# A change to a kernel

A Trainium2 kernel in raw Bass. Each change is traced through the code before it is run; then its result is given, and at the end why.

## The inputs

From the reference program:

~~~python
kernel_name = 'mk_decoder_preln_d2_seqx_r8_99a5a8'
~~~

The reference program's inputs, by name, type and shape:

~~~text
x: float32 [4, 256, 256]
ctx_2048: float32 [4, 256, 256]
itok_BxS_13_99985: int32 [4, 256]
L0_attn_Wqkv: float32 [256, 768]
L0_attn_Wo: float32 [256, 256]
L0_ffn_Wg: float32 [16, 256]
L0_ffn_W1: float32 [16, 176, 256]
L0_ffn_W3: float32 [16, 176, 256]
L0_ffn_W2: float32 [16, 256, 176]
L0_ffn_Ws1: float32 [352, 256]
L0_ffn_Ws3: float32 [352, 256]
L0_ffn_Ws2: float32 [256, 352]
L1_attn_w_qkv: float32 [768, 256]
L1_attn_w_proj: float32 [256, 256]
L1_ffn_w_gate: float32 [1024, 256]
L1_ffn_w_up: float32 [1024, 256]
L1_ffn_w_down: float32 [256, 1024]
L1_ffn_ln_weight: float32 [1024]
~~~

## The kernel

This version passes the check below. Parts that the changes do not touch are left out, as marked.

~~~python
from contextlib import ExitStack
import numpy as np
import concourse.bass as bass
from concourse import mybir
ALU = mybir.AluOpType
ACT = mybir.ActivationFunctionType
AX = mybir.AxisListType
F32 = mybir.dt.float32
F16 = mybir.dt.float16
BF16 = mybir.dt.bfloat16
I32 = mybir.dt.int32
U32 = mybir.dt.uint32
RADD = bass.bass_isa.ReduceOp.add
RMAX = bass.bass_isa.ReduceOp.max
P = 128
B, S, D = 4, 256, 256
T = B * S
KT = D // P
JT = S // P
# ... lines 20 to 59 left out
def is_mixed(it):
    return 2 <= it < ITS
W_COLS = KT * MOE_PAD
W_SLICE = W_COLS // B
HASH_ROW = 64
TERN = 2048
def max_bank(it, n):
    return 2 if is_mixed(it - 1) else MAX_BANKS[n % 3]
def exp_bank(it, n):
    return 2 if is_mixed(it) else 2 + 2 * (n % 2)
def back_bank(it):
    return 0 if is_mixed(it) else 1
# ... lines 72 to 79 left out
def constants():
# ... lines 81 to 86 left out
    th = np.outer(np.arange(S, dtype=np.float32), inv).astype(np.float32)
    cos, sin = np.cos(th).astype(np.float32), np.sin(th).astype(np.float32)
    c[:, C_COS:C_COS + 32] = np.repeat(cos, 2, axis=1).reshape(JT, P, HD).transpose(1, 0, 2).reshape(P, 32)
    s2 = np.stack([-sin, sin], axis=-1).reshape(S, HD)
# ... lines 91 to 107 left out
        self.sem, self.per = sem, per
    def at(self, turn, k):
        return turn * self.per + k
def decoder(nc, x, tok, w0, wg, ctxT, w1, w3, w2, tern, lnw, const, ident16, sel0, sel1, out):
    ctx = ExitStack()
    with ctx:
        cursor = [-(-nc.sbuf_base // 32) * 32]
        def sb(name, shape, dt, at=None):
# ... lines 116 to 126 left out
        id16 = sb("id16", [P, P], F16)
# ... lines 128 to 153 left out
        yah = sb("yah", [P, 3, KT, S], F16)
        yal = sb("yal", [P, 3, KT, S], F16)
        qTs, kTs = zip(*[(sb(f"qT{n}", [P, H // 2, S], F16), sb(f"kT{n}", [P, H // 2, S], F16)) for n in range(2)])
# ... lines 157 to 167 left out
        yTh = sb("yTh", [P, KT, S], F16)
        yTl = sb("yTl", [P, KT, S], F16)
# ... lines 170 to 178 left out
        mT = sb("mT", [P, S], BF16)
        oTs = sb("oTs", [P, 2, S], F32)
# ... lines 181 to 207 left out
        ctk = sb("ctk", [P, JT, P], F16)
        cT = sb("cT", [HASH_ROW + E1, T], F16)
# ... lines 210 to 244 left out
        fyT = sb("fyT", [P, 2, KT, S], F16, at=w_at + 45376)
        ps = ctx.enter_context(nc.psum_tensor("ps", [P, 8, 512], F32))
        def bank16(n, dt=F16):
            return ps[:, n, :].bitcast(dt)
# ... lines 249 to 289 left out
        st_a = sig("st_a", 2)
        st_d = sig("st_d", 2)
        s_max = sig("s_max", 6)
        mx_ok = sig("mx_ok", 12)
# ... lines 294 to 312 left out
        ctk_ok = sig("ctk_ok")
        lg_ex = sig("lg_ex")
        cw_T = sig("cw_T")
        cw_ok = sig("cw_ok")
# ... lines 317 to 347 left out
        for it in range(ITS):
# ... lines 349 to 353 left out
        for it in range(ITS):
# ... lines 355 to 358 left out
        for it in range(ITS):
# ... lines 360 to 363 left out
        def _(sp):
# ... lines 365 to 367 left out
            sp.dma_start(id16[:, :], ident16).then_inc(d_c.sem, 16)
# ... lines 369 to 393 left out
        def _(g):
# ... lines 395 to 441 left out
            g.memset(ctk[:, :, :], 1.0).then_inc(k_pool.sem, 1)
# ... lines 443 to 501 left out
        def _(pe):
            def turn32(src, ready, value, bank=7):
                pe.wait_ge(ready, value)
                for kt in range(KT):
                    for j in range(JT):
                        mm = pe.transpose(ps[:, bank, kt * S + j * P:kt * S + (j + 1) * P],
                                          src[:, j, kt * P:(kt + 1) * P], ident)
                mm.then_inc(fT.sem, 1)
            def turn16(src, ready, value):
                pe.wait_ge(ready.sem, value)
                for kt in range(KT):
                    for j in range(JT):
                        mm = pe.transpose(bank16(7)[:, kt * S + j * P:kt * S + (j + 1) * P],
                                          src[:, j, kt * P:(kt + 1) * P], id16[:, :])
# ... lines 516 to 522 left out
            def unit(n):
                first = 8 * (n // 3)
                return ([first + 2 * i for i in range(4)], P) if n % 3 == 0 else \
                       ([first + 4 * (n % 3 - 1) + 2 * i for i in range(2)], S)
            def stack(it, u):
                if u == 0:
                    pe.wait_ge(qk_st.sem, qk_st.at(it, 2))
                    pe.wait_ge(v_ok.sem, v_ok.at(it, 2))
                if u == 2:
                    pe.wait_ge(st_a.sem, st_a.at(it, 1))
                if u == 3:
                    pe.wait_ge(st_d.sem, st_d.at(it, 1))
                src = (qst, kst)[u % 2]
                for pair in range(4):
                    for j in range(JT):
                        h = 8 * (u // 2) + 2 * pair
                        mm = pe.transpose(bank16(6 + u % 2)[:, pair * S + j * P:pair * S + (j + 1) * P],
                                          src[:, j, h:h + 2, :].rearrange("p h c -> p (h c)"), id16[:, :])
                mm.then_inc(st_T.sem, 1)
            def scores_max(it, n):
                if it == ITS:
                    return
                qT, kT = qTs[it % 2], kTs[it % 2]
                if n % 3 == 0:
                    pe.wait_ge(st_a.sem, st_a.at(it, n // 3 + 1))
                    pe.wait_ge(st_d.sem, st_d.at(it, n // 3 + 1))
                if is_mixed(it - 1):
                    if n == 0:
                        pe.wait_ge(p_ok.sem, p_ok.at(it - 1, 12))
                    else:
                        pe.wait_ge(mx_ok.sem, mx_ok.at(it, 2 * n))
                elif n >= 3:
                    pe.wait_ge(mx_ok.sem, mx_ok.at(it, 2 * (n - 3) + 2))
                elif n < 2 and it:
                    pe.wait_ge(p_ok.sem, p_ok.at(it - 1, 10 + 2 * n))
                elif n == 2 and it:
                    pe.wait_ge(o_ok.sem, o_ok.at(it - 1, 2))
                tiles, width = unit(n)
                qt = 0 if n % 3 == 0 else 1
                first = max_bank(it, n)
                for par in range(2):
                    bank = ps[:, first + par, :].rearrange("p (h k) -> p h k", k=width)
                    pe.matmul(bank[:, :, width - P:width], idb[:, :], mask_qk[:, 0:len(tiles), :],
                              start=True, stop=False, skip_group_check=True)
                for i, h in enumerate(tiles):
                    for par in range(2):
                        r = 64 * par
                        mm = pe.matmul(ps[:, first + par, i * width:(i + 1) * width],
                                       qT[r:r + 48, h // 2, qt * P:(qt + 1) * P], kT[r:r + 48, h // 2, 0:width],
                                       start=False, stop=True, skip_group_check=True)
# ... lines 573 to 578 stand in the diff
                mm.then_inc(m_T.sem, 1)
            def scores_exp(it, n):
                qT, kT = qTs[it % 2], kTs[it % 2]
                back_by = 1 if is_mixed(it) else 2
                if n == 0:
                    pe.wait_ge(m_ok.sem, m_ok.at(it, 1))
                if n >= back_by:
                    pe.wait_ge(p_ok.sem, p_ok.at(it, 2 * (n - back_by) + 2))
                tiles, width = unit(n)
                kt, q0 = (1, P) if n % 3 == 0 else (0, 0)
                first = exp_bank(it, n)
                for par in range(2):
                    bank = ps[:, first + par, :].rearrange("p (h q) -> p h q", q=width)
                    pe.matmul(bank[:, :, 0:P], idb[:, :], mask_kq[:, 0:len(tiles), :],
                              start=True, stop=False, skip_group_check=True)
                for i, h in enumerate(tiles):
                    for part in range(2):
                        for par in range(2):
                            r = 64 * par
                            dst = ps[:, first + par, i * width:(i + 1) * width]
                            if part == 0:
                                pe.matmul(dst, selh[r:r + 48, h + par, :], mT[r:r + 48, q0:S],
                                          start=False, stop=False, skip_group_check=True)
                            else:
                                mm = pe.matmul(dst, kT[r:r + 48, h // 2, kt * P:(kt + 1) * P],
                                               qT[r:r + 48, h // 2, q0:S], start=False, stop=True, skip_group_check=True)
                mm.then_inc(s_exp.sem, 1)
            def values(it, grp):
                vt = vts[it % 2]
                at = (grp % 2) * S
                pe.wait_ge(p_ok.sem, p_ok.at(it, 6 * (grp // 2) + 4 + 2 * (grp % 2)))
                if grp == 0 and is_mixed(it) and it <= B:
                    pe.wait_ge(lg_d.sem, it)
                if grp == 2:
                    pe.wait_ge(oT_ok.sem, oT_ok.at(it, 1))
                    if is_mixed(it):
                        pe.wait_ge(o_ok.sem, o_ok.at(it, 1))
                for c in range(4):
                    pe.matmul(ps[32 * c:32 * c + 32, 0, at:at + S], vt[:, 0, 4 * grp + c, :],
                              pk0[:, grp % 2, c % 2, (c // 2) * S:(c // 2 + 1) * S],
                              start=True, stop=False, tile_position=(0, 32 * c), skip_group_check=True)
                for c in range(4):
                    i = 2 * (grp % 2) + c // 2
                    mm = pe.matmul(ps[32 * c:32 * c + 32, 0, at + P:at + S], vt[:, 1, 4 * grp + c, :],
                                   pk1[grp // 2][:, c % 2, i * P:(i + 1) * P],
                                   start=False, stop=True, tile_position=(0, 32 * c), skip_group_check=True)
                mm.then_inc(av_ok.sem, 1)
            def back(it, h):
                pe.wait_ge(oT_ok.sem, oT_ok.at(it, h + 1))
                if h:
                    pe.wait_ge(o_ok.sem, o_ok.at(it, 1))
                elif not is_mixed(it) and it:
                    pe.wait_ge(lg_d.sem, it)
                for grp in range(2):
                    for j in range(JT):
                        mm = pe.transpose(ps[:, back_bank(it), grp * S + j * P:grp * S + (j + 1) * P],
                                          oTs[:, grp, j * P:(j + 1) * P], ident)
                mm.then_inc(oo_ps.sem, 1)
            def first_turn(it):
                if it == ITS:
                    return
                if 1 < it <= B + 1:
                    pe.wait_ge(x_ok.sem, 2 * (it - 1))
                elif it > B + 1:
                    pe.wait_ge(f_lo.sem, f_turn["tail", it - B - 2] + 1)
                if it < B:
                    turn32(y, y_ok.sem, ln_turn["head", it] + 1)
                else:
                    turn16(qh, hq_ok, it - B + 1)
            def project(it, j):
                if it == ITS:
                    return
                if j == 0:
                    pe.wait_ge(f_lo.sem if it < B else q_ev.sem, (f_turn if it < B else q_turn)["head", it] + 1)
                    if it == B:
                        pe.wait_ge(tern_q.sem, 1)
                else:
                    pe.wait_ge(rope_ok.sem, rope_ok.at(it, 1))
                    pe.wait_ge(v_ok.sem, v_ok.at(it, 1))
                lh = lambda kt: yTh[:, kt, j * P:(j + 1) * P]
                ll = lambda kt: yTl[:, kt, j * P:(j + 1) * P]
                for bank, a, z in ((6, 0, 512), (7, 512, QKV)):
                    if it < B:
                        mm = three(ps[:, bank, 0:z - a], lh, ll, lambda kt: W(w0h, kt, a, z), lambda kt: W(w0l, kt, a, z))
                    else:
                        for kt in range(KT):
                            mm = pe.matmul(ps[:, bank, 0:z - a], lh(kt), wt0[:, kt * QKV + a:kt * QKV + z],
                                           start=(kt == 0), stop=(kt == 1))
# ... lines 667 to 675 stand in the diff
            def logits(b):
                pe.wait_ge(f_lo.sem, f_turn["router", b] + 1)
                s = slot_of("moe", b)
                for j in range(JT):
                    rows = slice(j * P, (j + 1) * P)
                    mm = three(ps[:, back_bank(b + 1), j * E0:(j + 1) * E0],
                               lambda kt: yah[:, s, kt, rows], lambda kt: yal[:, s, kt, rows],
                               lambda kt: WG(w0h, kt), lambda kt: WG(w0l, kt))
                mm.then_inc(lg_ok.sem, 1)
            def gate(n):
                kind, b, p = pair_of(n)
                if n:
                    if kind == "moe":
                        pe.wait_ge(e_hb.sem, n)
                    else:
                        pe.wait_ge(e_hc.sem, n)
                if p == 0:
                    pe.wait_ge(f_lo.sem, f_turn["router" if kind == "moe" else "tail", b] + 1)
                first_product(n, 0, gate_bank(n), e_a)
            def up(n):
                kind, b, p = pair_of(n)
                if kind == "moe":
                    if n:
                        pe.wait_ge(e_hc.sem, n)
                    first_product(n, 1, up_bank(n), e_b)
            def first_product(n, which, bank, ready):
                kind, b, p = pair_of(n)
                s = slot_of(kind, b)
                for par in range(tiles_of(n)):
                    for m, (a, c) in enumerate(((0, 0), (0, 1), (1, 0))):
                        for kt in range(KT):
                            w = (wh, wl)[a][which][:, kt * MOE_PAD + (2 * p + par) * P:kt * MOE_PAD + (2 * p + par + 1) * P] \
                                if kind == "moe" else (ch, cl)[a][:, p, kt, par * P:(par + 1) * P]
                            mm = pe.matmul(ps[:, bank, par * S:(par + 1) * S], w, (yah, yal)[c][:, s, kt, :],
                                           start=(m == 0 and kt == 0), stop=(m == 2 and kt == KT - 1))
                mm.then_inc(ready.sem, 1)
            def spread(n):
                kind, b, p = pair_of(n)
                if kind == "moe":
                    pe.wait_ge(e_sil.sem, n + 1)
                rows = slice(0, 33) if kind == "moe" else slice(HASH_ROW, HASH_ROW + E1)
                for par in range(tiles_of(n)):
                    mm = pe.matmul(ps[:, spread_bank(n), par * S:(par + 1) * S],
                                   sels[rows, (2 * p + par) * P:(2 * p + par + 1) * P],
                                   cT[rows, b * S:(b + 1) * S], start=True, stop=True)
                mm.then_inc(e_c.sem, 1)
            def down(n):
# ... lines 723 to 729 left out
                for par in range(last + 1):
                    for j in range(JT):
                        for a, c in ((0, 0), (0, 1), (1, 0)):
                            w = (wh, wl)[c][2][:, (2 * p + par) * D:(2 * p + par + 1) * D] if kind == "moe" else \
                                (ch, cl)[c][:, p, par, :]
                            mm = pe.matmul(ps[:, 1, j * D:(j + 1) * D],
                                           (hh, hl)[a][:, n % 2, par * S + j * P:par * S + (j + 1) * P], w,
# ... lines 737 to 752 left out
            def phase_a(it):
                routes = 1 <= it <= B
# ... lines 755 to 766 left out
                if routes:
                    router_norm_turned(it - 1)
                ups(it, 1)
                scores_exp(it, 2)
                outs(it, 1)
                if it + 1 >= B:
                    project(it + 1, 0)
                gates(it, 2)
                if routes:
                    logits(it - 1)
                values(it, 0)
                ups(it, 2)
                scores_exp(it, 3)
                outs(it, 2)
                values(it, 1)
                gates(it, 3)
                ups(it, 3)
                back(it, 0)
                project(it + 1, 1)
                scores_exp(it, 4)
                outs(it, 3)
                gates(it, 4)
                scores_exp(it, 5)
                ups(it, 4)
                outs(it, 4)
                values(it, 2)
                gates(it, 5)
                if it + 1 < ITS:
                    stack(it + 1, 0)
                    stack(it + 1, 1)
                ups(it, 5)
                if it + 1 < ITS:
                    stack(it + 1, 2)
                    stack(it + 1, 3)
                outs(it, 5)
                values(it, 3)
                scores_max(it + 1, 0)
                gates(it, 6)
                back(it, 1)
                ups(it, 6)
                scores_max(it + 1, 1)
                outs(it, 6)
            def phase_b0(it):
                gates(it, 7)
                turn32(o, o_ok.sem, o_ok.at(it, 2))
# ... lines 812 to 823 stand in the diff
                               lambda kt: yTl[:, kt, j * P:(j + 1) * P], lambda kt: WO(w0h, kt), lambda kt: WO(w0l, kt))
                mm.then_inc(att_ok.sem, 1)
                gates(it, 8)
                scores_max(it + 1, 3)
                ups(it, 8)
                outs(it, 8)
                turn16(qq, q_ok, it + 1)
                gates(it, 9)
                scores_max(it + 1, 4)
                ups(it, 9)
                if it == 0:
                    pe.wait_ge(c_done.sem, 1)
                pe.wait_ge(q_ev.sem, q_turn["context", it] + 1)
                for j in range(JT):
                    for kt in range(KT):
                        mm = pe.matmul(ps[:, 6 + j, kt * D:(kt + 1) * D], yTh[:, kt, j * P:(j + 1) * P],
                                       c8[:, it, kt, :], start=True, stop=True)
# ... lines 841 to 846 stand in the diff
                maxima_turned(it + 1)
                gates(it, 11)
                ups(it, 11)
                outs(it, 11)
                gates(it, 12)
                ups(it, 12)
                outs(it, 12)
                outs(it, 13)
            def phase_b1(it):
                b = it - B
                gates(it, 7)
                scores_max(it + 1, 2)
                ups(it, 7)
# ... lines 860 to 868 stand in the diff
                    for kt in range(KT):
                        mm = pe.matmul(ps[:, 6, j * D:(j + 1) * D], yTh[:, kt, j * P:(j + 1) * P],
                                       wt0[:, 1536 + kt * D:1536 + (kt + 1) * D], start=(kt == 0), stop=(kt == 1))
                mm.then_inc(att_ok.sem, 1)
                ups(it, 8)
                scores_max(it + 1, 4)
                outs(it, 8)
                gates(it, 9)
# ... lines 877 to 882 stand in the diff
                ups(it, 10)
                turn32(yr, y_ok.sem, ln_turn["tail", b] + 1)
                outs(it, 10)
                gates(it, 11)
                ups(it, 11)
                outs(it, 11)
                gates(it, 12)
                ups(it, 12)
                outs(it, 12)
                outs(it, 13)
            pe.wait_ge(d_c.sem, 32)
            W = lambda t, kt, a, z: t[:, kt * QKV + a:kt * QKV + z]
            WO = lambda t, kt: t[:, 1536 + kt * D:1536 + (kt + 1) * D]
            WG = lambda t, kt: t[:, 2048 + kt * E0:2048 + (kt + 1) * E0]
            first_turn(0)
            pe.wait_ge(w0_lo.sem, 1)
            project(0, 0)
            project(0, 1)
            pe.wait_ge(t_ok.sem, 1)
            for n in range(2 * B):
                mm = pe.transpose(bank16(5)[0:E1, n * P:(n + 1) * P], toh[:, n, :], id16[:, :])
            mm.then_inc(t_T.sem, 1)
            for u in range(4):
                stack(0, u)
            pe.wait_ge(k_dve.sem, 1)
            pe.wait_ge(k_pool.sem, 3)
            pe.wait_ge(cw_ok.sem, 1)
            for n in range(6):
                scores_max(0, n)
            maxima_turned(0)
            for it in range(B):
                if it == 2:
                    pe.wait_ge(wst_lo.sem, 3 * B)
                    pe.wait_ge(d_sel.sem, 48)
                phase_a(it)
                phase_b0(it)
            for it in range(B, ITS):
                phase_a(it)
                phase_b1(it)
            pe.wait_ge(f_lo.sem, 4 * B)
            for k in range(HASH_PAIRS):
                gates(ITS, k)
                outs(ITS, k)
            outs(ITS, HASH_PAIRS)
# ... lines 927 to 939 left out
            def rounded_turned(b):
                pe.wait_ge(q_ok.sem, 2 * B + b + 1)
                for kt in range(KT):
                    for j in range(JT):
                        mm = pe.transpose(bank16(6)[:, kt * S + j * P:kt * S + (j + 1) * P],
                                          qq[:, j, kt * P:(kt + 1) * P], id16[:, :])
# ... lines 946 to 975 left out
        def _(act):
            first_cols = KT * QKV
            def split_hi(kind, b, dst, bank=7):
                act.wait_ge(fT.sem, f_turn[kind, b] + 1)
                act.activation(dst, ps[:, bank, :].rearrange("p (k t) -> p k t", k=KT), ACT.Copy).then_inc(f_hi.sem, 1)
            def quantised(kind, b):
                act.wait_ge(q_T.sem, q_turn[kind, b] + 1)
                act.activation(yTh[:, :, :], bank16(7)[:, 0:KT * S].rearrange("p (k t) -> p k t", k=KT),
                               ACT.Copy).then_inc(q_ev.sem, 1)
# ... lines 985 to 988 left out
                elif older is not None:
                    act.wait_ge(e_a.sem, pairs_upto(*older))
                split_hi("router" if kind == "moe" else "tail", b, yah[:, slot_of(kind, b), :, :], bank)
            def stacks(it, j):
                if it == ITS:
                    return
                act.wait_ge(rope_ok.sem, rope_ok.at(it, j + 1))
                q = rr[:, j, 0:D].rearrange("p (h c) -> p h c", h=H)
                k = rr[:, j, D:2 * D].rearrange("p (h c) -> p h c", h=H)
                act.activation(vts[it % 2][:, j, :, 0:HD], ps[:, 7, 0:D].rearrange("p (h c) -> p h c", h=H), ACT.Copy,
                               scale=1.0 if it < B else scalh[:, it % 2, j:j + 1]).then_inc(v_ok.sem, 1)
                for slot in range(2):
                    act.activation(qst[:, j, :, slot * HD:(slot + 1) * HD], q, ACT.Copy)
                    last = act.activation(kst[:, j, :, 2 * slot * HD:(2 * slot + 1) * HD], k, ACT.Copy)
                last.then_inc(qk_hi.sem, 1)
            def turned_queries(it, u):
                if it == ITS:
                    return
                act.wait_ge(st_T.sem, st_T.at(it, 2 * u + 1))
                act.activation(qTs[it % 2][:, 4 * u:4 * u + 4, :], bank16(6)[:, :].rearrange("p (a t) -> p a t", a=4),
                               ACT.Copy).then_inc(st_a.sem, 1)
            def maxima_high(it):
                act.wait_ge(mx_ok.sem, mx_ok.at(it, 12))
                for j in range(JT):
                    last = act.activation(mtok[:, j, :, 0:H], nmx[:, j, None, :].to_broadcast([P, 2, H]), ACT.Copy)
                last.then_inc(m_hi.sem, 1)
            def maxima_turned(it):
                act.wait_ge(m_T.sem, m_T.at(it, 1))
                act.activation(mT[:, :], bank16(0, BF16)[:, 0:S], ACT.Copy).then_inc(m_ok.sem, 1)
            def exponentials(it, n):
                act.wait_ge(s_exp.sem, s_exp.at(it, n + 1))
                if n > 3:
                    act.wait_ge(av_ok.sem, av_ok.at(it, n - 3))
                for par in range(2):
                    dst = pk1[n // 3][:, par, :] if n % 3 == 0 else pk0[:, n % 3 - 1, par, :]
                    act.activation(dst, ps[:, exp_bank(it, n) + par, :], ACT.Exp,
                                   scale=float(HD) ** -0.5).then_inc(p_ok.sem, 1)
            def first_turn(it):
                if it < B:
                    split_hi("head", it, yTh[:, :, :])
                elif it < ITS:
                    quantised("head", it)
            def router_exp(b):
                act.wait_ge(lg_d.sem, b + 1)
# ... lines 1033 to 1039 stand in the diff
                    act.wait_ge(c_done.sem, 1)
                    act.wait_ge(c_lo.sem, 1)
                act.activation(wh[n][:, b * W_SLICE:(b + 1) * W_SLICE], stage[:, n, :], ACT.Copy).then_inc(wst_hi.sem, 1)
            def magnitudes(n):
                act.wait_ge(d_ts.sem, 16 * (n + 1))
                cuts = (0, 768, 1536, 2048) if n == 0 else (0, 1024, 2048)
                for i, (a, z) in enumerate(zip(cuts, cuts[1:])):
                    if n or i:
                        act.wait_ge(abs_ok.sem, i + (2 * n + 1 if n else 0))
                    act.activation(absj[:, 0:z - a], tstage[:, a:z], ACT.Abs,
                                   accum_out=asum[:, i:i + 1]).then_inc(abs_ok.sem, 1)
            def silu_of(n):
                act.wait_ge(e_a.sem, n + 1)
                if n >= 2:
                    act.wait_ge(e_lo.sem, n - 1)
                w = tiles_of(n) * S
                act.activation(hs[:, n % 2, 0:w], ps[:, gate_bank(n), 0:w], ACT.Silu).then_inc(e_sil.sem, 1)
            def high_of(n):
                act.wait_ge(e_hc.sem, n + 1)
                if n >= 2:
                    act.wait_ge(e_dn.sem, n - 1)
                w = tiles_of(n) * S
                act.activation(hh[:, n % 2, 0:w], hs[:, n % 2, 0:w], ACT.Copy).then_inc(e_hi.sem, 1)
            def sil(it, k):
                if k < MIXED.get(it, (0, 0))[1]:
                    silu_of(MIXED[it][0] + k)
            def high(it, k):
                if k < MIXED.get(it, (0, 0))[1]:
                    high_of(MIXED[it][0] + k)
            def phase_a(it):
                routes = 1 <= it <= B
                exponentials(it, 0)
                sil(it, 0)
                if it + 1 < B:
                    first_turn(it + 1)
                exponentials(it, 1)
                high(it, 0)
                if it + 1 >= B:
                    first_turn(it + 1)
                if routes:
                    experts_hi("moe", it - 1, 0)
                if it == 1:
                    slices(1, 2)
                sil(it, 1)
                exponentials(it, 2)
                high(it, 1)
                if it < 2:
                    slices(2 * it, 0)
                sil(it, 2)
                if routes:
                    router_exp(it - 1)
                exponentials(it, 3)
                high(it, 2)
                stacks(it + 1, 0)
                if it < 2:
                    slices(2 * it, 1)
                sil(it, 3)
                exponentials(it, 4)
                high(it, 3)
                sil(it, 4)
                stacks(it + 1, 1)
                exponentials(it, 5)
                high(it, 4)
                turned_queries(it + 1, 0)
                sil(it, 5)
                turned_queries(it + 1, 1)
                high(it, 5)
                if it < 2:
                    slices(2 * it, 2)
                if it == 1:
                    slices(3, 0)
                if it == 2:
                    magnitudes(0)
                if it > B:
                    if it - B + 1 < 4:
                        magnitudes(it - B + 1)
                sil(it, 6)
                high(it, 6)
            def phase_b0(it):
# ... lines 1119 to 1126 stand in the diff
                quantised("context", it)
                high(it, 8)
                if it < 2:
# ... lines 1130 to 1135 stand in the diff
                high(it, 10)
                if it == 3:
                    magnitudes(1)
                sil(it, 11)
                high(it, 11)
                sil(it, 12)
                high(it, 12)
            def phase_b1(it):
                b = it - B
# ... lines 1145 to 1156 stand in the diff
                sil(it, 10)
                experts_hi("hash", b, 7)
                high(it, 10)
                sil(it, 11)
                high(it, 11)
                sil(it, 12)
                high(it, 12)
            act.wait_ge(d_wqkv.sem, 16)
            act.activation(w0h[:, 0:first_cols], w0s[:, 0:first_cols], ACT.Copy).then_inc(w0_hi.sem, 1)
            first_turn(0)
            act.wait_ge(d_w0.sem, 32)
            act.activation(w0h[:, first_cols:], w0s[:, first_cols:], ACT.Copy).then_inc(w0_hi.sem, 1)
            act.wait_ge(k_pool.sem, 3)
            stacks(0, 0)
            stacks(0, 1)
            act.wait_ge(t_T.sem, 1)
            act.activation(cT[HASH_ROW:HASH_ROW + E1, :], bank16(5)[0:E1, 0:T], ACT.Copy).then_inc(cw_ok.sem, 1)
            for u in range(2):
                turned_queries(0, u)
            maxima_high(0)
            maxima_turned(0)
            for it in range(B):
                phase_a(it)
                phase_b0(it)
            for it in range(B, ITS):
                phase_a(it)
                phase_b1(it)
            for k in range(HASH_PAIRS):
                sil(ITS, k)
                high(ITS, k)
            def rounded_turned(b):
                act.wait_ge(q_T.sem, 3 * B + b + 1)
                act.activation(fyT[:, b % 2, :, :], bank16(6)[:, 0:KT * S].rearrange("p (k t) -> p k t", k=KT),
                               ACT.Copy).then_inc(q_ev.sem, 1)
            def silu(t, c):
                b, j = divmod(t, 2)
                u = 2 * t + c
                act.wait_ge(f_gu.sem, f_gu.at(u, 1))
                act.activation(fs[:, j, c * 512:(c + 1) * 512], ps[:, 2 * (u % 2), :], ACT.Silu,
                               scale=gg[:, b % 2, 0, j:j + 1]).then_inc(f_sil.sem, 1)
            def squares(t):
                j = t % 2
                act.wait_ge(f_h.sem, f_h.at(t, 2))
                act.activation(fsq[:, j, :], fh[:, j, :], ACT.Square, scale=float(INNER) ** -0.5,
                               accum_out=ssq[:, j:j + 1]).then_inc(f_sq.sem, 1)
            def down(t):
                for c in range(2):
                    act.wait_ge(f_qT.sem, f_qT.at(t, c + 1))
                    act.activation(fqT[:, t % 2, 4 * c:4 * c + 4, :], ps[:, 4 + c, :].rearrange("p (c t) -> p c t", c=4),
                                   ACT.Copy, bias=-ROUND).then_inc(f_ev.sem, 1)
# ... lines 1207 to 1222 left out
        def _(dve):
# ... lines 1224 to 1325 left out
            def turned_keys(it, u):
# ... lines 1327 to 1329 left out
                dve.tensor_copy(kTs[it % 2][:, 4 * u:4 * u + 4, :],
                                bank16(7)[:, :].rearrange("p (a t) -> p a t", a=4)).then_inc(st_d.sem, 1)
            def maximum(it, n):
# ... lines 1333 to 1336 left out
                heads, width = (4, P) if n % 3 == 0 else (2, S)
                for par in range(2):
                    dve.tensor_reduce(nmx[:, int(n % 3 > 0), first + par:first + 2 * heads:2],
                                      ps[:, max_bank(it, n) + par, :].rearrange("p (h k) -> p h k", k=width),
                                      AX.X, ALU.max, negate=True).then_inc(mx_ok.sem, 1)
# ... lines 1342 to 1410 left out
            def router_experts(b):
                for j in range(JT):
                    last = TT(cw[:, j, :].rearrange("p (g e) -> p g e", g=4), prob[:, j, :].rearrange("p (g e) -> p g e", g=4),
                              gs[:, j, :, None].to_broadcast([P, 4, 4]), ALU.mult)
                link(last)
                for j in range(JT):
                    last = TT(mk[:, j, 0:E0].rearrange("p (g e) -> p g e", g=4), cw[:, j, :].rearrange("p (g e) -> p g e", g=4),
                              gs1[:, j, :, None].to_broadcast([P, 4, 4]), ALU.add)
                link(last)
                for j in range(JT):
                    last = dve.max(tt[:, j, :], mk[:, j, 0:E0])
                link(last)
                link(dve.tensor_copy(tt[:, :, 4:8], mk[:, :, 16:20]))
                for j in range(JT):
                    last = dve.match_replace(mr[:, j, :], tt[:, j, :], mk[:, j, :], 0.0)
                link(last)
                link(TT(cw[:, :, :], mk[:, :, 0:E0], mr[:, :, 0:E0], ALU.subtract))
                link(dve.tensor_copy(ctk[:, :, 0:E0], cw[:, :, :]))
                TT(ctk[:, :, E0:2 * E0], cw[:, :, :], ctk[:, :, 0:E0], ALU.subtract).then_inc(ctk_ok.sem, 1)
            def times_up(n):
# ... lines 1431 to 1433 left out
                w = tiles_of(n) * S
                TT(hs[:, n % 2, 0:w], hs[:, n % 2, 0:w], ps[:, up_bank(n), 0:w], ALU.mult).then_inc(e_hb.sem, 1)
            def times_share(n):
                dve.wait_ge(e_hb.sem, n + 1)
                dve.wait_ge(e_c.sem, n + 1)
                w = tiles_of(n) * S
                TT(hs[:, n % 2, 0:w], hs[:, n % 2, 0:w], ps[:, spread_bank(n), 0:w], ALU.mult).then_inc(e_hc.sem, 1)
            def low_of(n):
                dve.wait_ge(e_hi.sem, n + 1)
                w = tiles_of(n) * S
# ... lines 1444 to 1458 left out
            def phase_a(it):
                routes = 1 <= it <= B
                if it == 0:
                    first_weights_low(1)
                if routes:
# ... lines 1464 to 1469 left out
                if routes:
# ... lines 1471 to 1475 left out
                    context_scaled()
                low(it, 0)
                hb(it, 1)
                if routes:
                    experts_lo("moe", it - 1, 0)
                hc(it, 1)
                if routes:
                    router_scores(it - 1)
                if it + 1 >= B:
                    queries_keys(it + 1, 0)
                low(it, 1)
                hb(it, 2)
                if it == 0:
                    context_rounded(0)
                    context_rounded(1)
                turned(it, 0)
                hc(it, 2)
                if routes:
                    router_groups(it - 1)
                low(it, 2)
                normal(it, 0)
                hb(it, 3)
                queries_keys(it + 1, 1)
                hc(it, 3)
                low_parts(it + 1, 0)
                low(it, 3)
                hb(it, 4)
                if it == 0:
                    context_rounded(2)
                low_parts(it + 1, 1)
                hc(it, 4)
                turned_keys(it + 1, 0)
                low(it, 4)
                hb(it, 5)
                if it == 6:
                    experts_added("hash", 0)
                turned_keys(it + 1, 1)
                if it == 0:
                    context_rounded(3)
                turned(it, 1)
                hc(it, 5)
                maximum(it + 1, 0)
                normal(it, 1)
# ... lines 1519 to 1526 stand in the diff
            def ending(it):
                hb(it, 11)
                hc(it, 11)
                low(it, 11)
                hb(it, 12)
                hc(it, 12)
                low(it, 12)
                if it in MIXED:
                    if it < 2 + B:
                        experts_added("moe", it - 2)
                    elif it == 6:
                        experts_added("hash", 1)
                    else:
                        experts_added("hash", 2)
                if 2 <= it < ITS - 2:
                    moments_of("head", it + 2)
            xj = lambda b: xs[:, 2 * b:2 * b + 2, :]
            blocks = lambda t: t[:, :, :, :].rearrange("p e k (n c) -> p (e k n) c", n=2)
            def phase_b0(it):
                b = it
                split_lo("output", b, yTl[:, :, :], yTh[:, :, :])
                hb(it, 7)
                maximum(it + 1, 2)
                hc(it, 7)
                dve.wait_ge(att_ok.sem, b + 1)
                TT(xj(b), xj(b), ps[:, 6, :].rearrange("p (j d) -> p j d", j=JT), ALU.add).then_inc(x_ok.sem, 1)
                dve.wait_ge(x_ok.sem, 2 * b + 1)
                moments_of("context", b)
                low(it, 7)
                maximum(it + 1, 3)
                normalised("context", b)
                four = lambda t: t[:, :, :].rearrange("p j (k c) -> p (j k) c", k=KT)
                link(dve.tensor_reduce(am[:, 0:4], four(y), AX.X, ALU.max, apply_absolute_value=True))
                link(TS(sf[:, 0:4], am[:, 0:4], 1e-4, None, ALU.max))
                TS(sd[:, 0:4], sf[:, 0:4], 1.0 / FP8_MAX, None, ALU.mult)
                link(dve.reciprocal(ri[:, 0:4], sf[:, 0:4]))
                link(TS(sc[:, 0:4], ri[:, 0:4], FP8_MAX, None, ALU.mult))
                link(TT(four(cf), four(y), sc[:, 0:4, None].to_broadcast([P, 4, P]), ALU.mult))
                to_e4m3(qq[:, :, :].rearrange("p j d -> p (j d)"), cf[:, :, :].rearrange("p j d -> p (j d)"),
                        rA[:, :], rB[:, :]).then_inc(q_ok.sem, 1)
                hb(it, 8)
                hc(it, 8)
                if b < B - 2:
                    moments_of("head", b + 2)
                low(it, 8)
                maximum(it + 1, 4)
# ... lines 1573 to 1578 stand in the diff
                low(it, 9)
                maxima_low(it + 1)
                if b < B - 2:
                    first_norm(b + 2)
                hb(it, 10)
                dve.wait_ge(xa_ok.sem, b + 1)
                scaled = rr[:, :, :].rearrange("p j (k n c) -> p (j k n) c", k=KT, n=2)
                link(TT(scaled, ps[:, 6:8, :].rearrange("p j (k n c) -> p (j k n) c", k=KT, n=2),
                        cmb[:, :, :, :].rearrange("p j k n -> p (j k n)")[:, :, None].to_broadcast([P, 8, P]), ALU.mult))
                link(TT(xj(b), xj(b), rr[:, :, 0:D], ALU.add))
                TT(xj(b), xj(b), rr[:, :, D:2 * D], ALU.add).then_inc(x_ok.sem, 1)
                dve.wait_ge(x_ok.sem, 2 * b + 2)
                hc(it, 10)
                low(it, 10)
                ending(it)
            def phase_b1(it):
                b = it - B
                int8(o, [(scal[:, :], 1)])
                hb(it, 7)
                maximum(it + 1, 2)
                hc(it, 7)
                low(it, 7)
                maximum(it + 1, 3)
                dve.wait_ge(att_ok.sem, it + 1)
                for j in range(JT):
                    last = dve.scalar_tensor_tensor(tile_of(b, j), ps[:, 6, j * D:(j + 1) * D], scal[:, j:j + 1],
                                                    tile_of(b, j), ALU.mult, ALU.add)
                last.then_inc(xt_ok.sem, 1)
                hb(it, 8)
                dve.wait_ge(xt_ok.sem, b + 1)
                moments_of("tail", b)
                maximum(it + 1, 4)
# ... lines 1611 to 1616 stand in the diff
                low(it, 9)
                maxima_low(it + 1)
                hb(it, 10)
                hc(it, 10)
                experts_lo("hash", b, 7)
                low(it, 10)
                ending(it)
            dve.wait_ge(d_x.sem, 16)
            moments_of("head", 0)
            constants_made()
            normalised("head", 0, y, False)
            first_weights_low(0)
            first_low(0)
            queries_keys(0, 0)
            token_experts()
            context_amax()
            queries_keys(0, 1)
            for j in range(JT):
                low_parts(0, j)
            for u in range(2):
                turned_keys(0, u)
            maximum(0, 0)
            dve.wait_ge(d_rest.sem, 16)
            moments_of("head", 1)
            for n in range(1, 6):
                maximum(0, n)
            maxima_low(0)
            first_norm(1)
            for it in range(B):
                phase_a(it)
                phase_b0(it)
            for it in range(B, ITS):
                phase_a(it)
                phase_b1(it)
            def rounded_norm(b):
                normalised("ffn", b)
                int8(y, [(gg[:, b % 2, 0, :], 2), (gg[:, b % 2, 1, :], 3)])
            def ffn_norm(b):
                moments_of("ffn", b)
                rounded_norm(b)
            dve.wait_ge(t_scale.sem, 4)
            for k in range(HASH_PAIRS):
                hb(ITS, k)
                if k == 0:
# ... lines 1661 to 1711 left out
def kernel(x, ctx_2048, itok_BxS_13_99985, L0_attn_Wqkv, L0_attn_Wo, L0_ffn_Wg, L0_ffn_W1, L0_ffn_W3, L0_ffn_W2,
# ... lines 1713 to 1743 left out
    out = nc.dram_tensor("out_x", (B, S, D), F32, kind="ExternalOutput").ap()
# ... lines 1745 to 1747 left out
~~~

## The check

Each version is built for the chip and then run in the instruction-level simulator with its race detector on. The run must end, and the outputs must be finite and agree with the reference within bounds. A version can fail by a data race, a semaphore race, a deadlock, NaN or inf, wrong values, a read of memory that it has not written, or a refusal by the build. The simulator fills memory that was never written with NaN and refuses most reads of bytes that still belong to an earlier tile.

## Change 1, to the kernel above

~~~diff
--- before.py
+++ after.py
@@ -573,6 +573,8 @@
                 mm.then_inc(s_max.sem, 1)
             def maxima_turned(it):
                 pe.wait_ge(m_lo.sem, m_lo.at(it, 1))
+                if 2 <= it <= B + 1:
+                    pe.wait_ge(cw_ok.sem, it)
                 for j in range(JT):
                     mm = pe.transpose(bank16(0, BF16)[:, j * P:(j + 1) * P],
                                       mtok[:, j, :, :].rearrange("p a c -> p (a c)"), idb[:, :])
@@ -667,9 +669,10 @@
                 mm.then_inc(qkv_ok.sem, 1)
             def router_turned(it):
                 pe.wait_ge(ctk_ok.sem, it)
-                pe.wait_ge(st_a.sem, st_a.at(it + 1, 2))
-                for j in range(JT):
-                    mm = pe.transpose(bank16(6)[:, j * P:(j + 1) * P], ctk[:, j, :], id16[:, :])
+                if not is_mixed(it):
+                    pe.wait_ge(mx_ok.sem, mx_ok.at(it + 1, 12))
+                for j in range(JT):
+                    mm = pe.transpose(bank16(0)[:, j * P:(j + 1) * P], ctk[:, j, :], id16[:, :])
                 mm.then_inc(cw_T.sem, 1)
             def router_norm_turned(b):
                 turn32(yr, y_ok.sem, ln_turn["router", b] + 1, bank=0)
@@ -812,12 +815,8 @@
                 ups(it, 7)
                 scores_max(it + 1, 2)
                 outs(it, 7)
-                if it:
-                    router_turned(it)
                 pe.wait_ge(f_lo.sem, f_turn["output", it] + 1)
-                if it:
-                    pe.wait_ge(cw_ok.sem, it + 1)
-                else:
+                if it == 0:
                     pe.wait_ge(w0_lo.sem, 2)
                 for j in range(JT):
                     mm = three(ps[:, 6, j * D:(j + 1) * D], lambda kt: yTh[:, kt, j * P:(j + 1) * P],
@@ -841,6 +840,8 @@
                 mm.then_inc(xa_ok.sem, 1)
                 outs(it, 9)
                 scores_max(it + 1, 5)
+                if it:
+                    router_turned(it)
                 gates(it, 10)
                 ups(it, 10)
                 outs(it, 10)
@@ -860,9 +861,6 @@
                 turn16(qq, q_ok, it + 1)
                 outs(it, 7)
                 scores_max(it + 1, 3)
-                if b == 0:
-                    router_turned(it)
-                    pe.wait_ge(cw_ok.sem, it + 1)
                 gates(it, 8)
                 pe.wait_ge(q_ev.sem, q_turn["output", b] + 1)
                 for j in range(JT):
@@ -877,6 +875,8 @@
                 scores_max(it + 1, 5)
                 ups(it, 9)
                 outs(it, 9)
+                if b == 0:
+                    router_turned(it)
                 if it + 1 < ITS:
                     maxima_turned(it + 1)
                 gates(it, 10)
@@ -1033,7 +1033,7 @@
                 act.activation(lex[:, :, :], lgt[:, :, :], ACT.Exp).then_inc(lg_ex.sem, 1)
             def router_turned(b):
                 act.wait_ge(cw_T.sem, b + 1)
-                act.activation(cT[0:33, b * S:(b + 1) * S], bank16(6)[0:33, 0:S], ACT.Copy).then_inc(cw_ok.sem, 1)
+                act.activation(cT[0:33, b * S:(b + 1) * S], bank16(0)[0:33, 0:S], ACT.Copy).then_inc(cw_ok.sem, 1)
             def slices(b, n):
                 act.wait_ge(d_wst[n].sem, 16 * b + 16)
                 if b == 1 and n == 0:
@@ -1119,8 +1119,6 @@
                 sil(it, 7)
                 split_hi("output", it, yTh[:, :, :])
                 high(it, 7)
-                if it:
-                    router_turned(it - 1)
                 if it < 2:
                     slices(2 * it + 1, 0 if it == 0 else 1)
                 sil(it, 8)
@@ -1130,6 +1128,8 @@
                     slices(2 * it + 1, 1 if it == 0 else 2)
                 sil(it, 9)
                 high(it, 9)
+                if it:
+                    router_turned(it - 1)
                 maxima_high(it + 1)
                 sil(it, 10)
                 maxima_turned(it + 1)
@@ -1145,12 +1145,12 @@
                 sil(it, 7)
                 quantised("output", b)
                 high(it, 7)
-                if b == 0:
-                    router_turned(it - 1)
                 sil(it, 8)
                 high(it, 8)
                 sil(it, 9)
                 high(it, 9)
+                if b == 0:
+                    router_turned(it - 1)
                 if it + 1 < ITS:
                     maxima_high(it + 1)
                     maxima_turned(it + 1)
@@ -1519,8 +1519,6 @@
                 low(it, 5)
                 hb(it, 6)
                 maximum(it + 1, 1)
-                if routes:
-                    router_experts(it - 1)
                 hc(it, 6)
                 low(it, 6)
                 dve.wait_ge(o_ok.sem, o_ok.at(it, 2))
@@ -1573,6 +1571,8 @@
                 for j in range(JT):
                     last = TT(cmb[:, j, :, :], sd[:, 2 * j:2 * j + 2, None].to_broadcast([P, KT, 2]), csw[:, b, :, :], ALU.mult)
                 link(last)
+                if b:
+                    router_experts(b - 1)
                 hb(it, 9)
                 hc(it, 9)
                 maximum(it + 1, 5)
@@ -1611,6 +1611,8 @@
                 hc(it, 8)
                 normalised("tail", b, yr, False)
                 low(it, 8)
+                if b == 0:
+                    router_experts(it - 1)
                 hb(it, 9)
                 maximum(it + 1, 5)
                 hc(it, 9)
~~~

### Trace

1. Hunks in order.
 - PE `maxima_turned` gains `cw_ok` ≥ it for 2 <= it <= B+1.
 - PE `router_turned` drops the `st_a` wait, adds `mx_ok.at(it + 1, 12)` when not mixed, and writes bank 0 instead of 6.
 - PE `phase_b0` loses the router call and the `cw_ok` wait before the bank 6 output product. The call returns after `scores_max(it + 1, 5)`.
 - PE `phase_b1`, b == 0: the call and its wait leave the slot after `scores_max(it + 1, 3)`. The call returns after `outs(it, 9)`.
 - ACT `router_turned` reads bank 0 rows 0:33, and moves behind `high(it, 9)` in both phases.
 - DVE `router_experts` moves from `phase_a` to before `hb(it, 9)` in both phases; it writes `cw`, `mk`, `tt`, `mr`, `ctk`.

2. Counts of `cw_ok`. The token copy gives 1, then `router_turned(b)` for b = 0..3 gives 2, 3, 4, 5. The callers are it = 1, 2, 3 in `phase_b0` and it = 4 in `phase_b1`. `maxima_turned(it + 1)` then waits for 2, 3, 4, 5. At it = 0 the argument is 1 and there is no wait; arguments 6 and 7 have none either. On DVE, `ctk_ok` is raised once for each it = 1..4 and PE waits for it, so the counts agree.

3. Could bank 0 still hold a score block at it = 1? `scores_max(2, n)` sees `is_mixed(1)` False and uses `MAX_BANKS[n % 3]`. The constant is left out, but n == 2 waits for `o_ok.at(it-1, 2)`, as suits banks 0 and 1, so n = 5 may be there. The new wait `mx_ok.at(2, 12)` needs both reductions of all six units. PE reaches it before its transposes, so DVE reads in bank 0 are finished whatever the constant is.

4. At it = 2, 3, 4 the iteration is mixed, and `max_bank(it + 1, n)` is 2, so scores fill banks 2 and 3. Bank 0 last held `values` and `back(it, 1)` (`back_bank` is 0). `normal(it, 1)` evacuates it. `phase_b0` has `turn32(o, o_ok.sem, o_ok.at(it, 2))` earlier on PE. In `phase_b1` PE passes `turn16(qq, q_ok, it + 1)`, whose source is `int8(o, ...)`, after `normal` on DVE. Logits in bank 0 were covered by `lg_d` in `values`. The bank is free before the new transposes.

5. Who writes bank 0 after the new transposes while ACT reads? In `phase_b0` PE runs `gates`, `ups`, `outs` of 10 and then `maxima_turned`. The `down` matmul uses bank 1. Definitions of gate, up and spread banks are left out. The old code had `values` groups in bank 0 interleaved with those same calls with no expert wait, which gives no sign of bank 0 being theirs. `maxima_turned` then waits for `cw_ok`, so its PE write follows the ACT read. The Trainium skill (PSUM) makes two engines in one bank and quadrant a collision; this wait closes it. In `phase_b1` the maxima call comes immediately after.

6. What did the removed waits hold for bank 6? The output product writes bank 6 after `stack` u = 0 and 2 used it. ACT reads those in `turned_queries(it+1, 0)` and `(it+1, 1)`. `st_a.at(it + 1, 2)` went with the router call, and `scores_max(it + 1, 3)` comes after the product in `phase_b0`. Question: does anything else order product after read? PE waits for `f_lo` of ("output", it), raised after DVE `split_lo`, whose source is the high half that ACT `split_hi("output", ...)` writes. That activation follows both `turned_queries` in the ACT queue, which the Trainium skill (PSUM) calls strict FIFO. At it = 0 the product was already ordered by this chain with no router call. The removed `cw_ok` wait only protected ACT's bank 6 read, which no longer exists. In `phase_b1` the retained `scores_max(it + 1, 3)` carries `st_a` value 2 before the product. Closed.

7. Cycle check, it = 1..3. PE at the router call needs `ctk_ok`. DVE `router_experts` stands after `maximum(it + 1, 4)`, `hc(it, 8)` and `low(it, 8)`, whose PE parts were issued earlier. The extra `mx_ok` 12 at it = 1 needs `maximum(2, 5)`, fed by `scores_max(2, 5)`, just before on PE; `hb` and `hc` of 9 there have no pairs to wait for under `is_mixed`, and `ups`, `outs` of 9 are earlier anyway. ACT `router_turned(it - 1)` waits for `cw_T` behind `high(it, 9)`, which needs `e_hc` from DVE `hc(it, 9)`. That in turn needs the spread of 9, issued in `ups` or `outs` of 9, both before the router on PE. `maxima_high` follows, then `maxima_low` on DVE, then PE `maxima_turned`. ACT does not wait for anything PE issues later. No cycle.

8. it = 4. PE: `ups(it, 9)`, `outs(it, 9)`, router, maxima. DVE: `router_experts(3)` after `low(it, 8)`, then `hb(it, 9)`. ACT: `high(it, 9)`, router, `maxima_high(5)`, `maxima_turned(5)`. PE in `maxima_turned(5)` needs `m_lo` after `low(it, 9)`, satisfied by `high(it, 9)`. All advance.

9. Shares in `cT`. `spread` reads columns of batch b without its own `cw_ok` wait. `experts_added("moe", it - 2)` at the end of it places batch b in iteration b + 2. Batch 0 is written at it = 1 and PE waits for `cw_ok` 2 in `maxima_turned(2)`, before `phase_a(2)`. Batch 3: written at it = 4, waited for as 5 before it = 5. The MIXED table is left out, but this fits. Other batches use different columns and hash rows begin at 64.

10. Reuse of `ctk`. DVE overwrites it at it = 2 after `att_ok` ≥ 3, raised by a PE product behind `router_turned(1)` in program order; matmuls complete in order per the Trainium skill (TensorE). At it = 4, `att_ok` ≥ 5 is likewise behind it. RAW on DVE scratch keeps its `link` calls, and the next `router_scores` is an iteration later. `sd` is read by the `cmb` operation before, and `link(last)` still follows. Aliases of `prob`, `gs`, `gs1`, `mk` are in left-out lines; the printed operations between old and new place name none of them.

11. Legality: the fp16 view of bank 0 takes [P, 256] halves from fp16 `ctk` with `id16`. ACT reads 33 rows of 256 columns, as before. `bank16(0, BF16)` is used later, after the wait.

12. Weighing. The riskiest new access is the ACT read of bank 0 against `maxima_turned`, closed by `cw_ok`; next is the bank 6 product without `st_a`, closed by the `f_hi`/`f_lo` chain. Residual doubt lies in hidden scratch aliases. The forecast is a pass.

Verdict before the run: it passes the check (chance of passing: 84 in 100).

### Result

The version passed the check. It also gave the right result on a Trainium2 chip.

## Why change 1 passed

A near version failed with a data race:

~~~text
PsumBankConflict: PSUM bank conflict (core 0): PE WRITE(ps) and the earlier DVE READ(ps) both use PSUM bank 0, partitions 0-31, and nothing orders them: the earlier instruction is DVE instruction #226 and engine PE is only synchronized with DVE instructions through #225.
Prior Instruction I-6945 : DVE TensorReduce wait:S[s_max]>=18 out=[dt.float32@nmx_103_set+28:[[32, 128], [2, 2]]] in=[dt.float32@ps_set:[[4096, 128], [256, 2], [1, 256]]] op=AluOpType.max axis=AxisListType.X negate=True  update:S[mx_ok]++1
[cut]
~~~

From that version to this one:

~~~diff
--- before.py
+++ after.py
@@ -670,4 +670,6 @@
             def router_turned(it):
                 pe.wait_ge(ctk_ok.sem, it)
+                if not is_mixed(it):
+                    pe.wait_ge(mx_ok.sem, mx_ok.at(it + 1, 12))
                 for j in range(JT):
                     mm = pe.transpose(bank16(0)[:, j * P:(j + 1) * P], ctk[:, j, :], id16[:, :])
~~~

The change most easily breaks at `router_turned(1)`, the one call in an unmixed iteration. There `max_bank(2, n)` takes `MAX_BANKS[n % 3]`, and `scores_max(2, 5)` is issued on PE just before the new transposes into bank 0.

`pe.wait_ge(ctk_ok.sem, it)` does not cover the reader. On DVE, `router_experts(b - 1)` stands before `maximum(it + 1, 5)`, so `ctk_ok` can rise before that reduction is issued.

The near version's message names the pair. `S[s_max]>=18` is `s_max.at(2, 6)`, so the reader is unit 5 of turn 2. The `nmx` offset 28 is 16 + 12, which fits. The input is bank 0, width 256. PE was synchronised only through DVE #225, likely the instruction that raises `ctk_ok`; the read is #226. The writer is likely the first router transpose.

The only differing lines, `if not is_mixed(it): pe.wait_ge(mx_ok.sem, mx_ok.at(it + 1, 12))`, require all twelve reductions, which includes #226. For it = 2, 3, 4 the score banks are 2 and 3, so no such reader exists in bank 0.

The rule comes from the message and from the Trainium skill (PSUM): accesses by two engines to one bank and quadrant must be ordered. After ACT's read, `cw_ok` holds `maxima_turned`.

The trace in hindsight. The forecast was right. Step 3 decided it: it asked whether unit 5 might still be in bank 0 and closed it with `mx_ok.at(2, 12)`. The near version's message confirms that unit 5 of turn 2 was in bank 0, which step 3 could only call possible because `MAX_BANKS` is left out.

One sentence of step 6 is false: the removed `cw_ok` wait did not only protect ACT's bank 6 read. The removed wait also ordered ACT's write of `cT` before the matmuls of `spread` in the next iteration, though the wait for `e_sil` in `spread` orders that too: `sil` of that iteration stands behind `router_turned` on ACT. The new wait in `maxima_turned` takes over that duty, as step 9 finds, so the forecast is not affected.

Steps 5, 7, 9 and 10 rested partly on left-out lines: the gate, up and spread banks, the body of `outs`, the MIXED table and the scratch aliases. The simulator pass with the race detector settles the deadlock and race doubts there for that check. The correct result on the chip is shown separately, by its own run.

To carry over. When a PE write moves to a PSUM bank shared with score blocks, check the bank's last reader on the other engine: a semaphore raised by an instruction that precedes that reader in its queue does not cover it.
